# A change to a kernel

A Trainium2 kernel in raw Bass. Each change is traced through the code before it is run; then its result is given, and at the end why.

## The inputs

From the reference program:

~~~python
kernel_name = 'mk_audio_tower_d2_tok_audfeat1024_r4_10583d'
~~~

The reference program's inputs, by name, type and shape:

~~~text
x: float32 [64, 64, 256]
L0_tok_W1: float32 [1024, 256]
L0_tok_b1: float32 [256]
L0_tok_W2: float32 [256, 256]
L0_tok_b2: float32 [256]
L0_attn_w_q: float32 [256, 256]
L0_attn_w_k: float32 [256, 256]
L0_attn_w_v: float32 [256, 256]
L0_attn_w_o: float32 [256, 256]
L0_ffn_w_gate: float32 [256, 8]
L0_ffn_w_expert: float32 [256, 256]
L0_ffn_b_expert: float32 [256]
L1_attn_phazor_real: float32 [256]
L1_attn_phazor_imag: float32 [256]
L1_attn_phazor_init_real: float32 [256]
L1_attn_phazor_init_imag: float32 [256]
L1_attn_last_conv_real: float32 [256]
L1_attn_last_conv_imag: float32 [256]
L1_ffn_Wg: float32 [256, 8]
L1_ffn_W1: float32 [8, 256, 512]
L1_ffn_W2: float32 [8, 256, 512]
L1_ffn_W3: float32 [8, 512, 256]
~~~

## The kernel

This version passes the check below. Parts that the changes do not touch are left out, as marked.

~~~python
from contextlib import ExitStack
import concourse.bass as bass
from concourse import mybir
F32 = mybir.dt.float32
BF16 = mybir.dt.bfloat16
I32 = mybir.dt.int32
ALU = mybir.AluOpType
ACT = mybir.ActivationFunctionType
AX = mybir.AxisListType.X
def audio_tower_kernel(
    nc, x, W1, b1, W2, b2, w_q, w_k, w_v, w_o, w_gate, w_expert, b_expert,
    ph_re, ph_im, pi_re, pi_im, lc_re, lc_im, Wg, M1, M2, M3, out,
):
    P = 128
    B, V, T_IN = x.shape
    DM = W1.shape[1]
    CH = DM // P
    STRIDE = 8
    L = T_IN // STRIDE
    NTOK = B * L
    TILES = NTOK // P
    TS = 4
    STEPS = TILES // TS
    SB = B // STEPS
    SN = TS * P
    BT = P // L
    NH = 16
    HD = DM // NH
    DBLK = DM // 32
    VW = HD + 1
    E = w_gate.shape[1]
    DE = DM + E
    CAPACITY = 100
    HID = M1.shape[2]
    HC = HID // P
    EPS = 1e-5
    MAGIC = 12582912.0
    SLOTS = (2 * NTOK + E * (P - 1)) // P
    FIRST = TILES - TS
    FULL = (2 * FIRST * P - E * (P - 1) + P - 1) // P
    REST = SLOTS - FULL
    FAR = float(P * 1024)
    assert L == 32 and BT == TS and HD == 16 and STEPS == 4 and SLOTS % 2 == 1 and FULL % 2 == 1
    xs = nc.dram_tensor("mixture_rows_in", [NTOK, DM], F32, kind="Internal").ap()
    ys = nc.dram_tensor("mixture_rows_out", [2 * NTOK + SLOTS * P, DM], F32, kind="Internal").ap()
# ... lines 46 to 48 left out
    with ExitStack() as ctx:
        def sb(name, shape, dt=F32):
            return ctx.enter_context(nc.sbuf_tensor(name, shape, dt))
        def sem(name):
            return ctx.enter_context(nc.semaphore(name))
        def part(t, lo, n):
            a = t[:]
            if len(a.shape) > 2:
                a = a.rearrange(" ".join(["p"] + [f"d{i}" for i in range(len(a.shape) - 1)]) + " -> p ("
                                + " ".join(f"d{i}" for i in range(len(a.shape) - 1)) + ")")
            return a[:, lo:lo + n]
# ... lines 60 to 75 left out
        WT = sb("WT", [P, CH, 4, DM], BF16)
        WE = sb("WE", [P, CH, DE])
# ... lines 78 to 85 left out
        H = sb("H", [P, TILES, DM])
        EO = sb("EO", [P, 2, TS, DE])
# ... lines 88 to 97 left out
        QT = sb("QT", [P, TS, DBLK, 32])
        KT = sb("KT", [P, TS, DBLK, 64])
        Eb = sb("Eb", [P, 2, NH, 32])
        PT = sb("PT", [P, 2, NH, 32])
        O = sb("O", [P, TS, DM])
        N3 = sb("N3", [P, TS, DM])
        xT3 = sb("xT3", [P, CH * SN])[:]
        RT = sb("RT", [P, CH * SN])[:]
        X4 = [part(m, 0, TS * DM).rearrange("p (t d) -> p t d", t=TS) for m in (Eb, PT, x1, vtok)]
        N3_late = X4[0]
        VX_W = BT * TS * NH * VW
# ... lines 109 to 113 left out
        RH = 3
# ... lines 115 to 118 left out
        uR = [part(ktok, u * CH * SN, CH * SN) for u in range(2)]
        uI = part(qtok, 0, CH * SN)
# ... lines 121 to 126 left out
        def in_eo(n):
            eo_at[0] += n
            return part(EO, eo_at[0] - n, n)
        def slot_tiles(n, t):
            return in_eo(n * t).bitcast(BF16).rearrange("p (k t a) -> p k t a", k=2, t=t)
        def table_tiles_of(n, t):
            return in_eo(2 * n * t).bitcast(BF16).rearrange("p (k t w a) -> p k t w a", k=2, t=t, w=2)
        cmp = in_eo(REST * E).rearrange("p (a e) -> p a e", e=E)
        first_slot, first_table = slot_tiles(FULL, FIRST), table_tiles_of(FULL, FIRST)
# ... lines 136 to 142 left out
        sil = part(QT, 0, 2 * HID).rearrange("p (u n) -> p u n", u=2)
        yrow = part(O, 0, 2 * DM).rearrange("p (u d) -> p u d", u=2)
        back = [part(m, 0, TILES * DM).rearrange("p (t d) -> p t d", t=TILES) for m in (M1s, M2s)]
        def stats(n):
            return {k: sb(f"{k}_{n}", s) for k, s in dict(
                st=[P, TS, 6], mv=[P, TS, 2], ve=[P, TS], rstd=[P, TS], bs=[P, 2, TS], bv=[P, 2, TS], bve=[P, TS],
                rsb=[P, TS], am=[P, TS], sa=[P, TS], s=[P, TS], sw=[P, 4, TS]).items()}
# ... lines 150 to 156 left out
        CT = sb("CT", [P, CH, L + 1])
        ST = sb("ST", [P, CH, L + 1])
        Wr = sb("Wr", [P, CH, L])
        Wi = sb("Wi", [P, CH, L])
        tmpT = sb("tmpT", [P, 4, CH, L])
        r0 = part(tmpT, 0, 8 * TS * E).rearrange("p (s t e) -> p s t e", s=8, t=TS)
# ... lines 163 to 171 left out
        dst_i = sb("dst_i", [P, SLOTS], I32)
        tb = sb("tb", [P, 14, E])
        exf = sb("exf", [P, SLOTS])
        exi = sb("exi", [P, SLOTS], I32)
        psum = ctx.enter_context(nc.psum_tensor("psum", [P, 8, 512], F32))
        bank = [psum[:, i, :] for i in range(8)]
        def banks(i):
            return psum[:, i:i + 2, :].rearrange("p a b -> p (a b)")
        d_w1, d_x0, d_x1, d_w2, d_b, d_att = (
            sem(n) for n in "d_w1 d_x0 d_x1 d_w2 d_b d_att".split())
        d_we, d_vec, d_moe, d_m3, d_vp = (
            sem(n) for n in "d_we d_vec d_moe d_m3 d_vp".split())
        d_xs = [sem(f"d_xs{i}") for i in range(STEPS)]
        d_out, d_fetch0, d_fetch1, d_deliver0, d_deliver1 = (
            sem(n) for n in "d_out d_fetch0 d_fetch1 d_deliver0 d_deliver1".split())
        g_const, g_pow = (sem(n) for n in "g_const g_pow".split())
        g_decay = sem("g_decay")
        v_tile, v_dst, v_ssm_added = (sem(n) for n in "v_tile v_dst v_ssm_added".split())
        v_chain, v_ask, v_batch_in, v_xq_rows, v_batch_att, v_oq_rows = (
            sem(n) for n in "v_chain v_ask v_batch_in v_xq_rows v_batch_att v_oq_rows".split())
        v_att_added, v_norm2, v_scales, v_qk, v_less_max, v_probsT = (
            sem(n) for n in "v_att_added v_norm2 v_scales v_qk v_less_max v_probsT".split())
        v_att_rows, v_abs_sum, v_ternary, v_ssm_out, v_mask = (
            sem(n) for n in "v_att_rows v_abs_sum v_ternary v_ssm_out v_mask".split())
        v_mask2, v_slot_expert, v_exp, v_gated, v_gate_in, v_final = (
            sem(n) for n in "v_mask2 v_slot_expert v_exp v_gated v_gate_in v_final".split())
        v_logit_gap, v_norm3_in, v_norm4_in, v_columns_read, v_hot, v_row, v_src = (
            sem(n) for n in "v_logit_gap v_norm3_in v_norm4_in v_columns_read v_hot v_row v_src".split())
        v_kept, v_ffn_added = (sem(n) for n in "v_kept v_ffn_added".split())
        v_norm1_in, v_att_scale, a_norm1, a_att_quant, a_in_quant = (
            sem(n) for n in "v_norm1_in v_att_scale a_norm1 a_att_quant a_in_quant".split())
        p_abs_sum, p_ternaryT, p_layer1, p_layer2, p_batch_in, p_xqT = (
            sem(n) for n in "p_abs_sum p_ternaryT p_layer1 p_layer2 p_batch_in p_xqT".split())
        p_qkv, p_scores, p_values, p_batch_att, p_oqT, p_proj = (
            sem(n) for n in "p_qkv p_scores p_values p_batch_att p_oqT p_proj".split())
        p_norm2T, p_expert, p_places, p_places2, p_norm3T, p_ssm_rows = (
            sem(n) for n in "p_norm2T p_expert p_places p_places2 p_norm3T p_ssm_rows".split())
        p_norm4T, p_logits, p_slotT, p_up_h, p_up_g, p_actT = (
            sem(n) for n in "p_norm4T p_logits p_slotT p_up_h p_up_g p_actT".split())
        p_down, p_table = (
            sem(n) for n in "p_down p_table".split())
        a_norm3, a_norm4, a_ternaryT, a_pad, a_hidden, a_xqT = (
            sem(n) for n in "a_norm3 a_norm4 a_ternaryT a_pad a_hidden a_xqT".split())
        a_qkv, a_exp, a_oqT, a_norm2T, a_norm3T, a_norm4T = (
            sem(n) for n in "a_qkv a_exp a_oqT a_norm2T a_norm3T a_norm4T".split())
        a_pair_gate, a_gate, a_decay, a_slotT, a_silu, a_actT = (
            sem(n) for n in "a_pair_gate a_gate a_decay a_slotT a_silu a_actT".split())
        a_slot_out, a_embed, a_expert, a_k_masked, a_part = (
            sem(n) for n in "a_slot_out a_embed a_expert a_k_masked a_part".split())
        a_sorted, v_sorted, v_biases = (sem(n) for n in "a_sorted v_sorted v_biases".split())
        d_back = [sem(f"d_back{t}") for t in range(STEPS)]
        block = ctx.enter_context(nc.Block())
        def wait(eng, s, n):
            if n > 0:
                eng.wait_ge(s, n)
        def done(slot, lag):
            return max(0, min(STEPS, slot - lag + 1))
        def together_of(i):
            return i - (D_LAG - B_LAG) + 1
        def step_of(slot, lag):
            i = slot - lag
            return i if 0 <= i < STEPS else None
        LAGS = range(8)
        A_LAG, B_LAG, C_LAG, D_LAG, N_LAG, S_LAG, R_LAG, L_LAG = LAGS
        SLOTS_OF_STEPS = L_LAG
        @block.sync
        def _(sp):
            w1_v = W1.rearrange("(v s r) d -> s v r d", s=2, r=STRIDE)
            xv = x.rearrange("b v t -> v b t")
            def load_x(i):
                s_x = (d_x0, d_x1)[i % 2]
                sp.dma_start(xin[0:64, i % 2], xv[:, SB * i:SB * (i + 1), :]).then_inc(s_x, 16)
                sp.dma_start(xin[64:128, i % 2, :, 0:T_IN - STRIDE],
                             xv[:, SB * i:SB * (i + 1), STRIDE:T_IN]).then_inc(s_x, 16)
            load_x(0)
            for s in range(2):
# ... lines 248 to 256 left out
            for i in range(2, STEPS):
                sp.wait_ge(a_sorted, i - 1)
                sp.wait_ge(v_sorted, i - 1)
                load_x(i)
            sp.wait_ge(g_const, 19)
            for i in range(STEPS):
                sp.wait_ge(a_qkv, TS * (i + 1))
# ... lines 264 to 279 left out
            for i in range(STEPS):
                sp.wait_ge(a_norm4, TS * (i + 1))
                sp.dma_start(xs_tiles[:, TS * i:TS * (i + 1), :], X4[i]).then_inc(d_xs[i], 16)
            sp.wait_ge(d_deliver0, 16 * ((SLOTS + 1) // 2))
            sp.wait_ge(d_deliver1, 16 * (SLOTS // 2))
            sp.wait_ge(p_down, SLOTS)
            for i in range(STEPS):
# ... lines 287 to 294 left out
        def _(pool):
            gp = nc.gpsimd
            gp.iota(row_no[:], pattern=[[1, P]], base=0, channel_multiplier=0,
                    allow_small_or_imprecise_dtypes=True).then_inc(g_const, 1)
            for t, v in ((ident_b, 0.0), (ident, 0.0), (tri_b, 1.0), (batch_mean, 1.0 / L), (ones_e, 1.0),
                         (ones, 1.0), (ones_b, 1.0), (mhalf, -0.5), (mask2, 0.0)):
                gp.memset(t[:], v).then_inc(g_const, 1)
            gp.iota(rank_w[:], pattern=[[-1, E]], base=E, channel_multiplier=0,
                    allow_small_or_imprecise_dtypes=True).then_inc(g_const, 1)
            gp.iota(slot_no[:], pattern=[[1, SLOTS]], base=0, channel_multiplier=0,
                    allow_small_or_imprecise_dtypes=True).then_inc(g_const, 1)
            pool.wait_ge(g_const, 12)
            for t in (ident_b, ident):
                gp.affine_select(out=t[:], in_=t[:], compare_op=ALU.not_equal, fill=1.0, base=0,
                                 pattern=[[-1, P]], channel_multiplier=1).then_inc(g_const, 1)
            gp.affine_select(out=tri_b[:], in_=tri_b[:], compare_op=ALU.is_ge, fill=0.0, base=0,
                             pattern=[[1, P]], channel_multiplier=-1).then_inc(g_const, 1)
            bm = batch_mean[:].rearrange("p (a b) -> p a b", b=L)
            gp.affine_select(out=bm, in_=bm, compare_op=ALU.is_ge, fill=0.0, base=0,
                             pattern=[[-L, BT], [0, L]], channel_multiplier=1).then_inc(g_const, 1)
            pool.wait_ge(g_const, 16)
            gp.affine_select(out=bm, in_=bm, compare_op=ALU.is_ge, fill=0.0, base=L - 1,
                             pattern=[[L, BT], [0, L]], channel_multiplier=-1).then_inc(g_const, 1)
            gp.memset(vtok[:], 1.0).then_inc(g_const, 1)
            gp.memset(Vx, 0.0).then_inc(g_const, 1)
            gp.iota(row_p[:], pattern=[[0, 1]], base=0, channel_multiplier=1,
                    allow_small_or_imprecise_dtypes=True).then_inc(g_const, 1)
            gp.iota(tile_no[:], pattern=[[TILES, 2], [1, TILES]], base=1, channel_multiplier=0,
                    allow_small_or_imprecise_dtypes=True).then_inc(g_const, 1)
            gp.iota(unread[:], pattern=[[P, SLOTS]], base=2 * NTOK + P, channel_multiplier=1,
                    allow_small_or_imprecise_dtypes=True).then_inc(g_const, 1)
            asked = [0]
            def power(dst, src):
                asked[0] += 1
                pool.wait_ge(v_ask, asked[0])
                gp.tensor_tensor(dst, src, mhalf[:, 0:src.shape[-1]], ALU.pow).then_inc(g_pow, 1)
            power(sv[:, 3, :], sv[:, 2, :])
            for slot in range(SLOTS_OF_STEPS):
                iA, iB, iC, iD, iN, iS, iR, iL = (step_of(slot, lag) for lag in LAGS)
                if iA == 0:
                    pool.wait_ge(a_decay, 1)
                    gp.memset(RT, 0.0).then_inc(g_decay, 1)
                    pool.wait_ge(g_decay, 1)
                    rt = RT.rearrange("p (c b l) -> p c b l", c=CH, l=L)
                    for c in range(CH):
                        gp.tensor_scalar(rt[:, c, :, 1:L], rt[:, c, :, 1:L], sv[:, 4, c:c + 1], None, ALU.add
                                         ).then_inc(g_decay, 1)
                if iB is not None:
                    power(SB1["rstd"][:], SB1["ve"][:])
                if iD is not None:
                    power(SD["rsb"][:], SD["bve"][:])
                if iB is not None:
                    power(SB1["rsb"][:], SB1["bve"][:])
                if iN is not None:
                    wait(pool, a_norm3, TS * iN)
                    power(SE["rstd"][:], SE["ve"][:])
                if iD is not None:
                    power(SD["rstd"][:], SD["ve"][:])
                if iR is not None:
                    wait(pool, a_norm4, TS * iR)
                    power(SR["rstd"][:], SR["ve"][:])
            last = STEPS - 1
            pool.wait_ge(a_norm4, TS)
            power(SR["rstd"][:], SR["ve"][:])
            power(SR2["rstd"][:], SR2["ve"][:])
            def fetch(j):
                if j == 0:
                    for i in range(last):
                        pool.wait_ge(d_xs[i], 16)
                    pool.wait_ge(v_src, 1)
                if j == FULL:
                    pool.wait_ge(d_xs[last], 16)
                    pool.wait_ge(v_src, 2)
                wait(pool, p_slotT, j - 1)
                gp.indirect_dma_start(xrow[:, j % 2, :], None, xs[0:FIRST * P, :] if j < FULL else xs,
                                      bass.IndirectOffsetOnAxis(ap=src_i[:, j:j + 1], axis=0)
                                      ).then_inc((d_fetch0, d_fetch1)[j % 2], 16)
            def deliver(j):
                if j == 0:
                    pool.wait_ge(v_dst, 1)
                if j == FULL:
                    pool.wait_ge(v_dst, 2)
                pool.wait_ge(a_slot_out, j + 1)
                gp.indirect_dma_start(ys, bass.IndirectOffsetOnAxis(ap=dst_i[:, j:j + 1], axis=0),
                                      yrow[:, j % 2, :], None).then_inc((d_deliver0, d_deliver1)[j % 2], 16)
            fetch(0)
            fetch(1)
            pool.wait_ge(a_norm3, TS * last)
            power(SE["rstd"][:], SE["ve"][:])
            fetch(2)
            for j in range(SLOTS):
                if j + 3 < SLOTS:
                    fetch(j + 3)
                if j == 5:
                    pool.wait_ge(a_norm4, TS * last)
                    power(SR["rstd"][:], SR["ve"][:])
                deliver(j)
        @block.scalar
        def _(act):
            a = nc.scalar
            def pad(i):
                act.wait_ge((d_x0, d_x1)[i % 2], 32 * (i // 2 + 1))
                a.activation(xin[64:128, i % 2, :, T_IN - STRIDE:T_IN],
                             xin[64:128, i % 2, :, T_IN - STRIDE - 1:T_IN - STRIDE].to_broadcast([64, SB, STRIDE]),
                             ACT.Copy).then_inc(a_pad, 1)
            def sort_x(i):
                act.wait_ge(a_pad, i + 1)
                wait(act, p_layer1, CH * (i - 1))
                a.activation(xr[:, i % 2, 0:RH], xin_r[:, i % 2, 0:RH], ACT.Copy).then_inc(a_sorted, 1)
# ... lines 404 to 414 left out
            def exps(i, batches):
                for b in batches:
                    act.wait_ge(v_less_max, BT * i + b + 1)
                    a.activation(Eb[:, b % 2], Eb[:, b % 2], ACT.Exp).then_inc(a_exp, 1)
            def gate_exp(i):
                act.wait_ge(v_gate_in, i + 1)
                a.activation(r0[:, 3], r0[:, 2], ACT.Exp).then_inc(a_gate, 1)
            def norm(S, i, rows, ready, signal):
                act.wait_ge(ready, i + 1)
                for t in range(TS):
                    a.activation(rows[:, t, :], H[:, TS * i + t, :], ACT.Identity, bias=S["am"][:, t:t + 1],
                                 scale=S["rstd"][:, t:t + 1]).then_inc(signal, 1)
            for slot in range(SLOTS_OF_STEPS):
                iA, iB, iC, iD, iN, iS, iR, iL = (step_of(slot, lag) for lag in LAGS)
                together = iB is not None and iD is not None
                def hidden(c):
                    act.wait_ge(p_layer1, CH * iA + c + 1)
                    wait(act, p_layer2, TS * iA)
                    a.activation(h1T[:, c, :], bank[6 + c], ACT.Relu, bias=b1c[:, c:c + 1]).then_inc(a_hidden, 1)
                if iA is not None:
# ... lines 435 to 439 left out
                    if iA + 1 < STEPS:
                        sort_x(iA + 1)
                if iN is not None:
                    gate_exp(iN)
                if together:
                    act.wait_ge(v_norm1_in, together_of(iB))
# ... lines 446 to 483 left out
                if iB is not None:
                    act.wait_ge(v_scales, iB + 1)
                    wait(act, v_qk, iB)
                    wait(act, d_vp, 16 * BT * TS * iB)
                    if iB == 0:
                        act.wait_ge(g_const, 18)
                    for t in range(TS):
                        act.wait_ge(p_qkv, TS * iB + t + 1)
                        qk = bank[(3, 5)[t % 2]]
                        a.activation(qtok[:, t, :], qk[:, 0:DM], ACT.Copy, scale=SB1["sw"][:, 0, t:t + 1])
                        a.activation(ktok[:, 0, DM * t:DM * (t + 1)], qk[:, DM:2 * DM], ACT.Copy,
                                     scale=SB1["sw"][:, 1, t:t + 1])
                        a.activation(vtok[:, t, :, 0:HD],
                                     bank[(2, 4)[t % 2]][:, 0:DM].rearrange("p (h d) -> p h d", d=HD),
                                     ACT.Copy, scale=SB1["sw"][:, 2, t:t + 1]).then_inc(a_qkv, 1)
                if iC is not None:
                    exps(iC, range(2, BT))
                if iN is not None:
                    wait(act, p_norm3T, iN)
                    norm(SE, iN, N3, v_norm3_in, a_norm3)
                    act.wait_ge(p_norm3T, iN + 1)
                    wait(act, v_columns_read, iN)
                    a.activation(xT3, banks(0), ACT.Copy).then_inc(a_norm3T, 1)
                if iD is not None:
                    act.wait_ge(p_norm2T, iD + 1)
                    wait(act, v_xq_rows, done(slot, B_LAG))
                    a.activation(xT.rearrange("p c n -> p (c n)"), banks(0), ACT.Copy).then_inc(a_norm2T, 1)
                if iD is not None:
                    wait(act, v_ffn_added, iD - 1)
                    for t in range(TS):
                        act.wait_ge(p_expert, TS * iD + t + 1)
                        a.activation(EO[:, iD % 2, t, :], bank[6 + t % 2][:, 0:DE], ACT.Copy).then_inc(a_expert, 1)
                if iB is not None:
                    act.wait_ge(v_qk, iB + 1)
                    kT = ktok[:, 1, :].rearrange("p (t n k) -> p t n k", t=TS, n=DBLK)
                    for h in range(2):
                        r = a.activation(KT[:, :, :, 32 * h:32 * (h + 1)], kT, ACT.Copy, scale=head_mask[:, h:h + 1])
# ... lines 521 to 524 left out
            def norm4_columns(i):
                act.wait_ge(p_norm4T, i + 1)
                wait(act, p_logits, i)
                a.activation(x4T.rearrange("p c n -> p (c n)"), banks(0), ACT.Copy).then_inc(a_norm4T, 1)
# ... lines 529 to 532 left out
            norm(SR, 1, X4[1], v_norm4_in, a_norm4)
            norm4_columns(1)
            act.wait_ge(p_expert, TS * STEPS)
            norm(SR2, 2, X4[2], v_norm4_in, a_norm4)
            norm4_columns(2)
            def table_rows(n):
                act.wait_ge(v_hot, n + 1)
                a.activation(tables[n][:, :, :, 1, :], in_slot[n], ACT.Copy, scale=row_p[:, 0:1]).then_inc(a_part, 1)
            table_rows(0)
            a.activation(silu_ready[:], row_p[:], ACT.Silu)
            def last_norm3():
                act.wait_ge(d_xs[0], 16)
                norm(SE, 3, N3_late, v_norm3_in, a_norm3)
            def last_norm3_columns():
                act.wait_ge(p_norm3T, STEPS)
                act.wait_ge(v_columns_read, STEPS - 1)
                for c in range(CH):
                    r = a.activation(xT3[:, SN * c:SN * (c + 1)], bank[(1, 7)[c]], ACT.Copy)
                r.then_inc(a_norm3T, 1)
            def last_norm4():
                act.wait_ge(d_vp, 16 * BT * TS * STEPS)
                norm(SR, 3, X4[3], v_norm4_in, a_norm4)
            def last_norm4_columns():
                act.wait_ge(p_norm4T, STEPS)
                act.wait_ge(p_logits, STEPS - 1)
                for c in range(CH):
                    r = a.activation(x4T[:, c, :], bank[(1, 7)[c]], ACT.Copy)
                r.then_inc(a_norm4T, 1)
            def slot_rows(j, u):
                act.wait_ge(p_slotT, j + 1)
                a.activation(xrT[:, u].rearrange("p c n -> p (c n)"), bank[0][:, 0:DM], ACT.Copy).then_inc(a_slotT, 1)
            def slot_silu(j, u):
                act.wait_ge(p_up_h, j + 1)
                a.activation(sil[:, u, :], bank[2], ACT.Silu).then_inc(a_silu, 1)
            def slot_act(j, u):
                act.wait_ge(p_actT, j + 1)
                a.activation(actT[:, u].rearrange("p c n -> p (c n)"), bank[4 + u], ACT.Copy).then_inc(a_actT, 1)
            def slot_out(j, u, stored):
                act.wait_ge(p_down, j + 1)
                if stored is not None:
                    act.wait_ge((d_deliver0, d_deliver1)[u], stored)
                a.activation(yrow[:, u, :], bank[6][:, 0:DM], ACT.Copy).then_inc(a_slot_out, 1)
            def slot_step(j, u, stored):
                slot_act(j, u)
# ... lines 577 to 605 left out
        def _(dve):
            v = nc.vector
            chain = [0]
            def ln(ins):
                chain[0] += 1
                ins.then_inc(v_chain, 1)
            def own():
                dve.wait_ge(v_chain, chain[0])
            asked = [0]
            def ask(ins):
                asked[0] += 1
                ins.then_inc(v_ask, 1)
            def answered(later=0):
                dve.wait_ge(g_pow, asked[0] - later)
            def sort_x(i):
                dve.wait_ge(a_pad, i + 1)
                wait(dve, p_layer1, CH * (i - 1))
                v.tensor_copy(xr[:, i % 2, RH:STRIDE], xin_r[:, i % 2, RH:STRIDE]).then_inc(v_sorted, 1)
            sort_x(0)
            dve.wait_ge(g_const, 16)
            ln(v.tensor_reduce(head_sum[:], ident[:].rearrange("p (b d) -> p b d", d=HD), AX, ALU.add))
            own()
# ... lines 628 to 728 left out
            def norm_stats(S, rows):
                for t_ in range(TS):
                    ln(v.bn_stats(S["st"][:, t_, :], rows(t_)))
                own()
                for t_ in range(TS):
                    ln(v.bn_aggr(S["mv"][:, t_, :], S["st"][:, t_, :]))
                own()
            def ask_rstd(S):
                ask(v.tensor_scalar(S["ve"][:], S["mv"][:, :, 1], EPS, None, ALU.add))
            def minus_mean(S, signal):
                v.scalar_tensor_tensor(S["am"][:], S["mv"][:, :, 0], -1.0, S["rstd"][:], ALU.mult, ALU.mult
                                       ).then_inc(signal, 1)
# ... lines 741 to 754 left out
            def minus_max(i, b):
                m = mx[:, b % 2, :]
                s_ = bank[b % 2].rearrange("p (h k) -> p h k", k=32)
                dve.wait_ge(p_scores, BT * i + b + 1)
                ln(v.tensor_reduce(m, s_, AX, ALU.max))
                own()
                wait(dve, v_probsT, BT * i + b - 1)
                v.tensor_tensor(Eb[:, b % 2], s_, m.rearrange("p (h a) -> p h a", a=1).to_broadcast([P, NH, 32]),
                                ALU.subtract).then_inc(v_less_max, 1)
            def turn(i, b):
                dve.wait_ge(a_exp, BT * i + b + 1)
                wait(dve, p_values, BT * i + b - 1)
                v.transpose(PT[:, b % 2].rearrange("p h k -> p (h k)"), Eb[:, b % 2].rearrange("p h k -> p (h k)")
                            ).then_inc(v_probsT, 1)
            te = lambda a_: a_.rearrange("p (t a) -> p t a", a=1).to_broadcast([P, a_.shape[-1], E])
            rw = lambda n_: rank_w[:].rearrange("p (a e) -> p a e", a=1).to_broadcast([P, n_, E])
            def best(logits, m, tie, oh, s1_, s2_):
                n_ = m.shape[-1]
                ln(v.tensor_reduce(m, logits, AX, ALU.max))
                own()
                ln(v.tensor_tensor(s1_, logits, te(m), ALU.is_equal))
                own()
                ln(v.tensor_tensor(s2_, s1_, rw(n_), ALU.mult))
                own()
                ln(v.tensor_reduce(tie, s2_, AX, ALU.max))
                own()
                ln(v.tensor_tensor(oh, s2_, te(tie), ALU.is_equal))
                own()
            cbl = lambda a_: a_.rearrange("p (c b l) -> p c b l", c=CH, l=L)
            tab = lambda a_: a_.rearrange("p c (a l) -> p c a l", a=1).to_broadcast([P, CH, SB, L])
            def top_expert(i):
                dve.wait_ge(a_expert, TS * (i + 1))
                lg0 = EO[:, i % 2, :, DM:DE]
                best(lg0, rg[:, 0, :], rg[:, 1, :], mask_b[:, TS * i:TS * (i + 1), :], r0[:, 0], r0[:, 1])
                v.tensor_tensor(r0[:, 2], lg0, te(rg[:, 0, :]), ALU.subtract).then_inc(v_gate_in, 1)
# ... lines 790 to 805 left out
                    r = v.scalar_tensor_tensor(H[:, n, :], EO[:, i % 2, t_, 0:DM], rg[:, 5, t_:t_ + 1], H[:, n, :],
                                               ALU.mult, ALU.add)
                r.then_inc(v_ffn_added, 1)
                dve.wait_ge(v_ffn_added, i + 1)
                norm_stats(SE, lambda t_: H[:, TS * i + t_, :])
                ask_rstd(SE)
            def state_re(i):
                uRs = uR[i % 2]
                dve.wait_ge(a_norm3T, i + 1)
                wait(dve, p_ssm_rows, i - 1)
                ln(v.tensor_tensor(cbl(uRs), cbl(xT3), tab(Wr[:]), ALU.mult))
                own()
                for c in range(CH):
                    ln(v.tensor_scalar(cbl(uRs)[:, c, :, 0], cbl(uRs)[:, c, :, 0], t[18][:, c:c + 1], None, ALU.add))
                own()
                ln(v.tensor_tensor_scan(uRs, RT, uRs, 0.0, ALU.mult, ALU.add))
            def state_im(i):
                v.tensor_tensor(cbl(uI), cbl(xT3), tab(Wi[:]), ALU.mult).then_inc(v_columns_read, 1)
                dve.wait_ge(v_columns_read, i + 1)
                for c in range(CH):
                    ln(v.tensor_scalar(cbl(uI)[:, c, :, 0], cbl(uI)[:, c, :, 0], t[19][:, c:c + 1], None, ALU.add))
                own()
                ln(v.tensor_tensor_scan(uI, RT, uI, 0.0, ALU.mult, ALU.add))
            def state_turn(i):
                uRs = uR[i % 2]
                ln(v.tensor_tensor(cbl(uRs), cbl(uRs), tab(CT[:, :, 0:L]), ALU.mult))
                own()
                ln(v.tensor_tensor(cbl(uI), cbl(uI), tab(ST[:, :, 0:L]), ALU.mult))
                own()
                v.tensor_tensor(uRs, uRs, uI, ALU.add).then_inc(v_ssm_out, 1)
            def ssm_added(i, S, rows):
                dve.wait_ge(p_ssm_rows, i + 1)
                hh = H[:, TS * i:TS * (i + 1), :].rearrange("p t d -> p (t d)")
                w = TS * DM // len(rows)
                for n_, r_ in enumerate(rows):
                    h_ = hh[:, w * n_:w * (n_ + 1)]
                    ln(v.tensor_tensor(h_, h_, r_, ALU.add))
                own()
                v.engine_nop().then_inc(v_ssm_added, 1)
                norm_stats(S, lambda t_: H[:, TS * i + t_, :])
                ask_rstd(S)
            for slot in range(SLOTS_OF_STEPS):
                iA, iB, iC, iD, iN, iS, iR, iL = (step_of(slot, lag) for lag in LAGS)
                if iD is not None:
                    norm_stats(SD, lambda t_: O[:, t_, :])
# ... lines 851 to 855 left out
                if iB is not None:
# ... lines 857 to 860 left out
                    def batch_var(later=0):
                        answered(later)
                        ln(v.tensor_tensor(SB1["bs"][:, 1, :], SB1["mv"][:, :, 1], SB1["rstd"][:], ALU.mult))
                        own()
                        v.tensor_tensor(SB1["bs"][:, 0, :], SB1["bs"][:, 1, :], SB1["rstd"][:], ALU.mult
                                        ).then_inc(v_batch_in, 1)
                if iN is not None:
                    if iN == 0:
                        dve.wait_ge(g_const, 22)
                    top_expert(iN)
                if iR is not None:
                    state_turn(iR)
                together = iB is not None and iD is not None
                if iD is not None:
# ... lines 875 to 891 left out
                    if together:
                        v.engine_nop().then_inc(v_att_scale, 1)
                    else:
                        for t_ in range(TS):
                            ln(v.tensor_scalar(O[:, t_, :], O[:, t_, :], SD["s"][:, t_:t_ + 1], MAGIC,
# ... lines 897 to 974 left out
                if iB is not None:
# ... lines 976 to 980 left out
                    v.transpose(QT[:].rearrange("p t n k -> p (t n k)"), qtok[:].rearrange("p t d -> p (t d)"))
                    v.transpose(ktok[:, 1, :], ktok[:, 0, :]).then_inc(v_qk, 1)
                if iC is not None:
                    dve.wait_ge(p_values, BT * (iC + 1))
                    wait(dve, p_norm2T, done(slot, D_LAG))
                    HB = NH // 4
# ... lines 987 to 1005 left out
            def top_two(lo, n, z):
                ts = slice(lo, lo + n)
                here = lg[:, ts, :]
                ln(v.tensor_copy(here, z[:, 0:n * E].rearrange("p (t e) -> p t e", e=E)))
                own()
                best(here, rs[:, 0, ts], rs[:, 1, ts], ra[:, 0, ts], ra[:, 2, ts], ra[:, 3, ts])
                ln(v.scalar_tensor_tensor(ra[:, 4, ts], ra[:, 0, ts], -1e30, here, ALU.mult, ALU.add))
                own()
                best(ra[:, 4, ts], rs[:, 2, ts], rs[:, 1, ts], ra[:, 1, ts], ra[:, 2, ts], ra[:, 3, ts])
                v.tensor_tensor(mask2[:, ts, :], ra[:, 0, ts], ra[:, 1, ts], ALU.add).then_inc(v_mask2, 1)
                v.tensor_tensor(rs[:, 3, ts], rs[:, 2, ts], rs[:, 0, ts], ALU.subtract).then_inc(v_logit_gap, 1)
            def ranks(lo, n, z):
                ln(v.tensor_copy(ra[:, 7, lo:lo + n, :], z[:, 0:n * E].rearrange("p (t e) -> p t e", e=E)))
                own()
            def whole(out, counts, half):
                ln(v.tensor_scalar(out, counts, half, 1.0 / P, ALU.add, ALU.mult))
                own()
                ln(v.tensor_scalar(out, out, MAGIC, None, ALU.add))
                own()
                ln(v.tensor_scalar(out, out, MAGIC, None, ALU.subtract))
                own()
            def full_blocks(counts):
                whole(F, counts, -(P - 1) / 2)
                ln(v.tensor_tensor_scan(F_end, ones_e[:], F, 0.0, ALU.mult, ALU.add))
                ln(v.tensor_scalar(F_lim, F, float(P), None, ALU.mult))
                own()
                ln(v.tensor_tensor(F_off, F_end, F, ALU.subtract))
                own()
                ln(v.tensor_scalar(F_at, F_off, float(P), -1.0, ALU.mult, ALU.add))
                own()
            def used_blocks():
                ln(v.tensor_scalar(left, F_off, -1.0, float(FULL), ALU.mult, ALU.add))
                own()
                ln(v.tensor_tensor(used, left, F, ALU.min))
                own()
                ln(v.tensor_scalar(used, used, 0.0, None, ALU.max))
                own()
                ln(v.tensor_scalar(R_lim, used, float(P), None, ALU.mult))
                own()
            def rest_blocks(counts):
                whole(blocks, counts, (P - 1) / 2)
                ln(v.tensor_tensor(rest, blocks, used, ALU.subtract))
                own()
                ln(v.tensor_tensor_scan(R_end, ones_e[:], rest, 0.0, ALU.mult, ALU.add))
                own()
                ln(v.tensor_tensor(R_off, R_end, blocks, ALU.subtract))
                own()
                ln(v.tensor_scalar(R_at, R_off, float(P), -1.0, ALU.mult, ALU.add))
                own()
            def positions(n, outside, limit, at):
                ln(v.tensor_tensor(ra[:, 2, 0:n], ra[:, 7, 0:n], eb(limit, n), outside))
                own()
                ln(v.scalar_tensor_tensor(ra[:, 3, 0:n], ra[:, 2, 0:n], FAR, ra[:, 7, 0:n], ALU.mult, ALU.add))
                own()
                ln(v.tensor_tensor(ra[:, 4, 0:n], ra[:, 3, 0:n], eb(at, n), ALU.add))
                own()
                ln(v.tensor_tensor(ra[:, 5:7, 0:n], ra[:, 0:2, 0:n], ra[:, 4:5, 0:n].to_broadcast([P, 2, n, E]), ALU.mult))
                own()
                ln(v.tensor_reduce(rs[:, 5:7, 0:n], ra[:, 5:7, 0:n], AX, ALU.add))
                own()
                whole(slot_in[:, :, 0:n], rs[:, 5:7, 0:n], -(P - 1) / 2)
            def early_rows(n):
                ln(v.tensor_tensor(ra[:, 5:7, 0:n], ra[:, 0:2, 0:n], ra[:, 7:8, 0:n].to_broadcast([P, 2, n, E]), ALU.mult))
                own()
                ln(v.tensor_reduce(rs[:, 5:7, 0:n], ra[:, 5:7, 0:n], AX, ALU.add))
                own()
                whole(place[:, :, 0:n], rs[:, 5:7, 0:n], -(P + 1) / 2)
                ln(v.scalar_tensor_tensor(row_of[:, :, 0:n], place[:, :, 0:n], -float(P), rs[:, 5:7, 0:n],
                                          ALU.mult, ALU.add))
                own()
                ln(v.tensor_scalar(row_of[:, :, 0:n], row_of[:, :, 0:n], 1.0, None, ALU.subtract))
                own()
            def slots_hot(which, tiles, n):
                v.tensor_tensor(in_slot[which], kt(slot_in[:, :, 0:tiles], n),
                                slot_no[:, 0:n].rearrange("p (k t s) -> p k t s", k=1, t=1).to_broadcast([P, 2, tiles, n]),
                                ALU.is_equal).then_inc(v_hot, 1)
            def table_tiles(which, tiles, n):
                dve.wait_ge(v_hot, which + 1)
                v.tensor_tensor(tables[which][:, :, :, 0, :], in_slot[which], kt(tile_no[:, :, 0:tiles], n), ALU.mult
                                ).then_inc(v_tile, 1)
            def rows_of(lo, n):
                ln(v.scalar_tensor_tensor(row_of[:, :, lo:lo + n], slot_in[:, :, lo:lo + n], -float(P),
                                          rs[:, 5:7, lo:lo + n], ALU.mult, ALU.add))
                own()
            def rows_hot(i):
                v.tensor_tensor(in_row[i], kt(row_of[:, :, TS * i:TS * (i + 1)], P),
                                row_no[:].rearrange("p (k t s) -> p k t s", k=1, t=1).to_broadcast([P, 2, TS, P]),
                                ALU.is_equal).then_inc(v_row, 1)
            def slot_experts(lo, n, ends):
                ln(v.tensor_tensor(cmp[:, 0:n], eb(ends, n),
                                   slot_no[:, 0:n].rearrange("p (s a) -> p s a", a=1).to_broadcast([P, n, E]), ALU.is_le))
                own()
                ln(v.tensor_reduce(exf[:, lo:lo + n], cmp[:, 0:n], AX, ALU.add))
                own()
                v.tensor_scalar(exi[:, lo:lo + n], exf[:, lo:lo + n], float(E - 1), None, ALU.min
                                ).then_inc(v_slot_expert, 1)
            def token_rows(z, lo, n, spare):
# ... lines 1103 to 1115 left out
                v.tensor_scalar(src_i[:, lo:lo + n], f[1], 0.0, None, ALU.max).then_inc(v_src, 1)
                v.tensor_copy(dst_i[:, lo:lo + n], f[0] if spare is None else f[2]).then_inc(v_dst, 1)
            state_turn(1)
            state_re(2)
# ... lines 1120 to 1149 left out
            def slot_gate(j, u):
                dve.wait_ge(a_silu, j + 1)
                dve.wait_ge(p_up_g, j + 1)
                v.tensor_tensor(sil[:, u, :], sil[:, u, :], bank[3], ALU.mult).then_inc(v_gated, 1)
# ... lines 1154 to 1208 left out
        def _(pe):
# ... lines 1210 to 1226 left out
            def layer2(i):
                pe.wait_ge(a_hidden, CH * (i + 1))
                if i == 0:
                    pe.wait_ge(d_w2, 16)
                    pe.wait_ge(v_biases, 1)
                for t in range(TS):
                    z = bank[6 + t // 2][:, DM * (t % 2):DM * (t % 2 + 1)]
                    for c in range(CH):
                        mm(z, h1T[:, c, P * t:P * (t + 1)], W2s[:, c, :], start=(c == 0), stop=False)
                    mm(z, ones_b[:], bias3[:, 0, :], start=False, stop=True).then_inc(p_layer2, 1)
            def scores(i, slot, batches):
                pe.wait_ge(a_k_masked, i + 1)
                wait(pe, a_norm2T, done(slot - 1, D_LAG))
                wait(pe, a_norm3T, done(slot - 1, N_LAG))
                for b in batches:
                    wait(pe, v_less_max, BT * i + b - 1)
                    for n in range(DBLK):
                        for t in range(TS):
                            last = mm(bank[b % 2][32 * t:32 * t + 32, 64 * n:64 * n + 64],
                                      QT[32 * b:32 * b + 32, t, n, :], KT[32 * b:32 * b + 32, t, n, :],
                                      start=True, stop=True)
                    last.then_inc(p_scores, 1)
            def values(i, slot, batches):
                pe.wait_ge(d_vp, 16 * BT * TS * (i + 1))
                wait(pe, a_qkv, TS * done(slot, B_LAG))
                pe.wait_ge(v_probsT, BT * i + batches[-1] + 1)
                for h in range(NH):
                    w = TS * VW
                    for b in batches:
                        last = mm(bank[2 + h // 4][32 * b:32 * b + 32, w * (h % 4):w * (h % 4 + 1)],
                                  PT[:, b % 2, h, :], Vx[:, b, :, h, :], start=True, stop=True)
                last.then_inc(p_values, len(batches))
            def state_rows(i, z):
                pe.wait_ge(v_ssm_out, i + 1)
                for t in range(TS):
                    for c in range(CH):
                        last = tr(z[t // 2][:, DM * (t % 2) + P * c:DM * (t % 2) + P * (c + 1)],
                                  uR[i % 2][:, SN * c + P * t:SN * c + P * (t + 1)], ident[:])
                last.then_inc(p_ssm_rows, 1)
            def norm3_columns(i, rows, z):
                for t in range(TS):
                    pe.wait_ge(a_norm3, TS * i + t + 1)
                    for c in range(CH):
                        last = tr(z[c][:, P * t:P * (t + 1)], rows[:, t, P * c:P * (c + 1)], ident[:])
                last.then_inc(p_norm3T, 1)
            def norm4_columns(i, z):
                for t in range(TS):
                    pe.wait_ge(a_norm4, TS * i + t + 1)
                    for c in range(CH):
                        last = tr(z[c][:, P * t:P * (t + 1)], X4[i][:, t, P * c:P * (c + 1)], ident[:])
                last.then_inc(p_norm4T, 1)
            def logits(i, z):
                pe.wait_ge(a_norm4T, i + 1)
                for t in range(TS):
                    for c in range(CH):
                        last = mm(z[:, E * t:E * (t + 1)], x4T[:, c, P * t:P * (t + 1)],
                                  Wgs[:, c, :], start=(c == 0), stop=(c == CH - 1))
                last.then_inc(p_logits, 1)
            def places0(i, to):
                pe.wait_ge(v_gate_in, i + 1)
                mk = mask_b[:]
                z = to[:, 0:TS * E].rearrange("p (t e) -> p t e", e=E)
                here = TS * i
                mm(z, tri_b[:], mk[:, here:here + TS, :], start=True, stop=False)
                for n in range(here):
                    mm(z, ones_b[:], mk[:, n:n + 1, :].to_broadcast([P, TS, E]), start=False, stop=False)
                for t in range(TS - 1):
                    last = mm(z[:, t + 1:TS, :], ones_b[:], mk[:, here + t:here + t + 1, :].to_broadcast([P, TS - 1 - t, E]),
                              start=False, stop=(t == TS - 2))
                last.then_inc(p_places, 1)
            for slot in range(SLOTS_OF_STEPS):
# ... lines 1298 to 1300 left out
                if iA == 0:
                    pe.wait_ge(g_const, 19)
                    pe.wait_ge(v_abs_sum, 1)
                    mm(bank[2][:, 0:4], ones[:], wsum[:], start=True, stop=True).then_inc(p_abs_sum, 1)
# ... lines 1305 to 1379 left out
                if iD is not None:
                    pe.wait_ge(v_norm2, iD + 1)
                    wait(pe, v_less_max, BT * done(slot, C_LAG))
                    wait(pe, a_norm3T, done(slot, N_LAG))
                    for c in range(CH):
                        for t in range(TS):
# ... lines 1386 to 1399 left out
            def places2(n, lo, hi, counted, z):
                pe.wait_ge(v_mask2, n + 1)
                w = hi - lo + counted
                zt = z[:, 0:w * E].rearrange("p (t e) -> p t e", e=E)
                mm(zt, tri_b[:], mask2[:, lo:lo + w, :], start=True, stop=False)
                for t in range(lo + w - 1):
                    here = max(t + 1, lo)
                    last = mm(zt[:, here - lo:w, :], ones_b[:], mask2[:, t:t + 1, :].to_broadcast([P, lo + w - here, E]),
                              start=False, stop=(t == lo + w - 2))
                last.then_inc(p_places2, 1)
            def slot_tables(n, tiles, width, z):
                pe.wait_ge(a_part, n + 1)
                pe.wait_ge(v_tile, n + 1)
                for t in range(tiles):
                    pe.wait_ge(v_row, t // TS + 1)
                    for k in range(2):
                        last = mm(z[:, 0:2 * width], in_row[t // TS][:, k, t % TS, :],
                                  tables[n][:, k, t].rearrange("p w a -> p (w a)"),
                                  start=(t == 0 and k == 0), stop=(t == tiles - 1 and k == 1))
                last.then_inc(p_table, 1)
            pe.wait_ge(a_norm3T, 3)
            pe.wait_ge(a_norm2T, STEPS)
            norm4_columns(0, bank[0:2])
# ... lines 1423 to 1443 left out
            def slot_rows(j, u, loads):
                pe.wait_ge(slot_in[u], loads)
                if isinstance(j, int) and j == 0:
                    pe.wait_ge(a_norm4T, 3)
                else:
                    pe.wait_ge(a_slotT, j)
                for c in range(CH):
                    last = tr(bank[0][:, P * c:P * (c + 1)], xrow[:, u, P * c:P * (c + 1)], ident[:])
                last.then_inc(p_slotT, 1)
            def slot_up(j, u):
                e = pe.value_load(exi[0:1, bass.ds(j, 1)], min_val=0, max_val=E - 1)
                pe.wait_ge(a_slotT, j + 1)
                for w, z, signal in ((M1s, bank[2], p_up_h), (M2s, bank[3], p_up_g)):
                    for c in range(CH):
                        last = mm(z, xrT[:, u, c, :], w[:, bass.ds(e, 1), c, :].rearrange("p a h -> p (a h)"),
                                  start=(c == 0), stop=(c == CH - 1))
                    last.then_inc(signal, 1)
            def slot_act(j, u):
                pe.wait_ge(v_gated, j + 1)
                for c in range(HC):
                    last = tr(bank[4 + u][:, P * c:P * (c + 1)], sil[:, u, P * c:P * (c + 1)], ident[:])
                last.then_inc(p_actT, 1)
            def slot_down(j, u):
                e = pe.value_load(exi[0:1, bass.ds(j, 1)], min_val=0, max_val=E - 1)
                pe.wait_ge(a_actT, j + 1)
                if not (isinstance(j, int) and j < 1):
                    pe.wait_ge(a_slot_out, j)
                for c in range(HC):
                    last = mm(bank[6][:, 0:DM], actT[:, u, c, :],
                              M3s[:, bass.ds(e, 1), c, :].rearrange("p a d -> p (a d)"),
                              start=(c == 0), stop=(c == HC - 1))
                last.then_inc(p_down, 1)
# ... lines 1476 to 1508 left out
_INS = ['x', 'L0_tok_W1', 'L0_tok_b1', 'L0_tok_W2', 'L0_tok_b2', 'L0_attn_w_q', 'L0_attn_w_k', 'L0_attn_w_v',
# ... lines 1510 to 1512 left out
_OUTS = [((64, 32, 256), 'float32')]
def kernel(**inputs):
# ... lines 1515 to 1520 left out
    for name in _INS:
        a = _np.ascontiguousarray(inputs[name])
        arrays[f"in_{name}_dram"] = a
        args.append(nc.dram_tensor(f"in_{name}_dram", a.shape, _mybir.dt.from_np(a.dtype), kind="ExternalInput").ap())
    for i, (shape, dtype) in enumerate(_OUTS):
        dt = _mybir.dt.from_np(_np.dtype(dtype))
        args.append(nc.dram_tensor(f"out_{i}_dram", shape, dt, kind="ExternalOutput").ap())
# ... lines 1528 to 1532 left out
~~~

## The check

Each version is built for the chip and then run in the instruction-level simulator with its race detector on. The run must end, and the outputs must be finite and agree with the reference within bounds. A version can fail by a data race, a semaphore race, a deadlock, NaN or inf, wrong values, a read of memory that it has not written, or a refusal by the build. The simulator fills memory that was never written with NaN and refuses most reads of bytes that still belong to an earlier tile.

## Change 1, to the kernel above

~~~diff
--- before.py
+++ after.py
@@ -376,7 +376,7 @@
                     pool.wait_ge(v_dst, 2)
                 pool.wait_ge(a_slot_out, j + 1)
                 gp.indirect_dma_start(ys, bass.IndirectOffsetOnAxis(ap=dst_i[:, j:j + 1], axis=0),
-                                      yrow[:, j % 2, :], None).then_inc((d_deliver0, d_deliver1)[j % 2], 16)
+                                      yrow[:, j % 2, :], None, compute_op=ALU.add).then_inc((d_deliver0, d_deliver1)[j % 2], 16)
             fetch(0)
             fetch(1)
             pool.wait_ge(a_norm3, TS * last)
~~~

### Trace

1. The diff has one hunk, in `deliver(j)` on the Pool queue. The indirect scatter from `yrow[:, j % 2, :]` into `ys` at rows `dst_i[:, j:j + 1]` gains `compute_op=ALU.add`. Buffers: `ys` (DRAM, Internal, `[2 * NTOK + SLOTS * P, DM]`, F32), `yrow` (part of `O`, F32), `dst_i` (I32). Semaphores `d_deliver0` and `d_deliver1` keep their +16. No shape, index or wait changes.

2. Legality. Is an accumulating indirect DMA allowed from this engine? `gp.indirect_dma_start` is issued on GpSimd, hence software descriptor generation. The Trainium skill's page "DMA: Bandwidth & Descriptors" ties per-element accumulate to SWDGE only, which is this queue. Source and destination are both F32, so no cast joins in. The source is SBUF, the destination DRAM, and neither is PSUM. Nothing here points to a build refusal.

3. What the DMA now does to memory. Before, each delivered row was a pure write of `ys[dst]`. Now it reads `ys[dst]`, adds `yrow`, and writes back. The question is who writes `ys[dst]` before the first deliver.

4. Writers of `ys`. It is declared by `ys = nc.dram_tensor("mixture_rows_out", [2 * NTOK + SLOTS * P, DM], F32, kind="Internal").ap()`. Its kind is Internal, so no input fills it. The printed writer is `deliver(j)` alone. The Pool memsets cover `ident_b`, `ident`, `tri_b`, `batch_mean`, `ones_e`, `ones`, `ones_b`, `mhalf`, `mask2`, `RT`, `vtok` and `Vx`, none of them `ys`. In the passing version no zero fill was needed, because a plain write covers each row before its reader.

5. Could the omitted lines zero `ys`? Lines 46 to 48, just after the declaration, are three lines and define at least `xs_tiles`; views of `ys` plausibly stand with it. Left-out sync lines 248 to 256 and 264 to 279 load weights and move Vx. A fill would need a source of zeros and a wait before `deliver(0)`. The waits of `deliver(0)` are `v_dst` at 1 and `a_slot_out` at 1, and neither is a DMA fill semaphore. The printed lines show no fill.

6. Run with numbers. x is `(64, T_IN // 8 = 32)` with output `(64, 32, 256)`, so DM = 256, NTOK = 2048, TILES = 16, and `ys` has 4096 + SLOTS * 128 rows. j = 0: wait `v_dst` 1 and `a_slot_out` 1, then gather-add 128 rows at `dst_i[:, 0:1]`. Every such row of `ys` is untouched at that moment, so the read half meets never-written DRAM, which the simulator holds as NaN. NaN + `yrow` = NaN. A middle j = FULL waits `v_dst` 2 and again addresses new rows. The last, j = SLOTS - 1, again addresses new rows.

7. Are destinations repeated, so that a race comes first? `unread` is built with base `2 * NTOK + P`, pattern `[[P, SLOTS]]` and channel_multiplier 1, so filler slots get distinct spare rows by slot and partition. Real rows are unique, one per (token, choice). But `token_rows` is partly left out. Distinct rows mean two delivers in flight do not touch the same bytes, so the accumulate adds no conflict between them on the printed lines.

8. Do readers still see ordered data? The sync engine waits `d_deliver0` for `16 * ((SLOTS + 1) // 2)` and `d_deliver1` for `16 * (SLOTS // 2)` before the final reads. Both counts are unchanged, and completion at the full count means the data landed. `slot_out` also waits on the deliver semaphore for its slot of `yrow` before overwriting it. The source side is closed.

9. How does the failure name itself? The first event is the accumulate's read of `ys` bytes that nothing wrote. Either the read is flagged as uninitialised, or NaN from the memory travels on. The simulator fills unwritten memory with NaN and its stated refusal of reads concerns bytes of an earlier tile; `ys` is one raw DRAM tensor and belonged to no earlier tile. So the arithmetic likely proceeds, and the NaN appears in `ys`. The root cause is a read of never-written memory; the visible symptom is NaN.

10. Weighing. The fault occurs on every schedule, at the first `deliver(0)`, with no race or deadlock ahead of it. Between the two names, the description of a read of never-written memory fits the cause, while NaN fill fits the detection: a finite check catches NaN in the accumulated rows or in the output. The forecast is NaN met from the first delivered slot on, with an uninitialised-read report the near alternative.

Verdict before the run: it produces NaN or inf (chance of passing: 4 in 100).

### Result

The version produced NaN or inf.

~~~text
NonfiniteError: mixture_rows_out has 131072 nan elements, 100%
~~~

## Trying a fix

Steps 3 to 6 found this: `compute_op=ALU.add` needs a defined start in `ys`. `mixture_rows_out` is `ys`; 131072 equals `TS * P * DM`, likely one final reading block, 100% NaN. Zeros must land before `deliver(0)`; freshly cleared `RT` supplies them without another buffer.

~~~diff
--- before.py
+++ after.py
@@ -187,4 +187,5 @@
         g_const, g_pow = (sem(n) for n in "g_const g_pow".split())
         g_decay = sem("g_decay")
+        d_clear = sem("d_clear")
         v_tile, v_dst, v_ssm_added = (sem(n) for n in "v_tile v_dst v_ssm_added".split())
         v_chain, v_ask, v_batch_in, v_xq_rows, v_batch_att, v_oq_rows = (
@@ -336,4 +337,10 @@
                     gp.memset(RT, 0.0).then_inc(g_decay, 1)
                     pool.wait_ge(g_decay, 1)
+                    cleared = ys.rearrange("(p a) d -> p (a d)", p=P)
+                    starts = range(0, cleared.shape[1], CH * SN)
+                    for lo in starts:
+                        n = min(CH * SN, cleared.shape[1] - lo)
+                        gp.dma_start(cleared[:, lo:lo + n], RT[:, 0:n]).then_inc(d_clear, 16)
+                    pool.wait_ge(d_clear, 16 * len(starts))
                     rt = RT.rearrange("p (c b l) -> p c b l", c=CH, l=L)
                     for c in range(CH):
~~~

The chunks cover every row of `ys`, spare rows included, from zeros that `g_decay` at 1 already guards. The full `d_clear` count holds Pool until all reads of `RT` and writes of `ys` are done, so both the decay additions and every `deliver` come later. Each row then receives one addend. One semaphore is added and no SBUF. Remaining risks are the semaphore budget, and a race report between two accumulating scatters in flight; distinct destinations speak against the latter. Chance of passing: 85 in 100.

The patched version passed the check.

The run confirms that `ys` filled with zeros lets the accumulating scatter pass; the patched version was not run on a chip. The patch cures the fault and keeps `compute_op=ALU.add`. It gives up overlap: Pool's decay additions on `RT` and all its later work wait for the whole fill. A separate zero buffer would let the `d_clear` wait move to `deliver(0)`. Reading 131072 as a final reading block guesses at left-out lines. The sentence "Each row then receives one addend" says too much: the scatters deliver SLOTS * P rows and `ys` has 2 * NTOK + SLOTS * P, so many rows receive none. That no row receives two rests on `token_rows`, which is partly left out.

## Why change 1 failed

The rule comes from the code and the Trainium skill's page "DMA: Bandwidth & Descriptors": an accumulating DMA reads its destination and writes it later, so the destination needs a defined value first. Before the change, the plain write in `deliver(j)` needed no earlier contents of `ys`. A chip would be harmed too: the code gives `ys` no initial value, so every delivered row would be its result plus whatever the DRAM held.

The trace in hindsight. The forecast was right. Steps 3, 4 and 6 decided it. Step 6 is false in "x is `(64, T_IN // 8 = 32)`": x has three dimensions `B, V, T_IN`, and 32 is L. Step 6 also says "gather-add 128 rows", but the offsets sit on the destination, so it is a scatter-add. NTOK = 2048, TILES = 16 and 4096 + SLOTS * 128 rows recount correctly. Step 5 guessed at left-out lines ("load weights and move Vx"). The failing result settles the doubt whether an unseen line fills `ys` first, and step 9's doubt over how the failure is named. The pass of the patched version, with the accumulate kept and zeros written first, bears out the cause, and no race between two delivers was reported.

To carry over. When a DMA write gains an accumulate op, check what has written each row that it adds to before that add; an Internal DRAM tensor that plain writes covered safely has no starting value to add to.
